# A change to a kernel

A Trainium2 kernel in raw Bass. Each change is traced through the code before it is run; then its result is given, and at the end why.

## The inputs

The reference program's inputs, by name, type and shape:

~~~text
x: float32 [1024, 512]
src: int32 [17408]
dst: int32 [17408]
L0_gnn_W_rel1: float32 [512, 512]
L0_gnn_b_rel1: float32 [512]
L0_gnn_W_root1: float32 [512, 512]
L0_gnn_W_lin1: float32 [512, 512]
L0_gnn_b_lin1: float32 [512]
L0_gnn_W_rel2: float32 [512, 512]
L0_gnn_b_rel2: float32 [512]
L0_gnn_W_root2: float32 [512, 512]
L0_gnn_W_lin2: float32 [512, 512]
L0_gnn_b_lin2: float32 [512]
L0_mix_ln1_s: float32 [2, 512]
L0_mix_ln1_b: float32 [2, 512]
L0_mix_Wq: float32 [2, 512, 512]
L0_mix_bq: float32 [2, 512]
L0_mix_Wk: float32 [2, 512, 512]
L0_mix_bk: float32 [2, 512]
L0_mix_Wv: float32 [2, 512, 512]
L0_mix_bv: float32 [2, 512]
L0_mix_Wo: float32 [2, 512, 512]
L0_mix_bo: float32 [2, 512]
L0_mix_proj: float32 [2, 256, 64]
L0_mix_ln2_s: float32 [2, 512]
L0_mix_ln2_b: float32 [2, 512]
L0_mix_W1: float32 [2, 512, 2048]
L0_mix_b1: float32 [2, 2048]
L0_mix_W2: float32 [2, 2048, 512]
L0_mix_b2: float32 [2, 512]
L0_ffn_router_w: float32 [512, 8]
L0_ffn_w1: float32 [8, 512, 32]
L0_ffn_b1: float32 [8, 32]
L0_ffn_w2: float32 [8, 32, 512]
L0_ffn_b2: float32 [8, 512]
L0_ffn_gamma: float32 [8, 512]
L0_ffn_beta: float32 [8, 512]
~~~

## The kernel

This version passes the check below. Parts that the changes do not touch are left out, as marked.

~~~python
import concourse.bass as bass
from concourse import mybir
from contextlib import ExitStack
N, D, P = 1024, 512, 128
NT, KT = N // P, D // P
H = 2
NH, DH, M = 8, 64, 256
MT = M // P
E_TOT = 2 * 8192 + 1024
EC = E_TOT // P
WIN, NW = 64, N // 64
FIXED, LOOPED = 8, 2
FIELD = 256
EXP, EF = 8, 32
SET = 32
FC = 4
LAYERS = 2
# ... lines 18 to 24 left out
BANKS = 4
# ... lines 26 to 40 left out
QK_ORDER = by_halves(("k",)) + by_halves(("q",))
# ... lines 42 to 82 left out
        pair, s = divmod(g, NT // 2)
# ... lines 84 to 93 left out
def ddk_jobs(pair, tiles=range(NT // 2)):
    return [("ddk", pair, s, j) for s in tiles for j in range(2)]
def ddk_ahead(g):
    pair, s = divmod(g, NT // 2)
# ... lines 98 to 131 left out
def masks(h):
    return [("mask", q, m, h) for q in range(2) for m in range(2)]
def both_z(t):
    return [("z", q, t) for q in range(2)]
def scales(t):
    return [("beta", t), ("gamma", 0, t), ("gamma", 1, t)]
HALF_NT = NT // H
TAIL_A = numbered(
    [("conv", h, m) for h in range(H) for m in range(KT)][:-1]
    + [("turn", 0, k) for k in range(KT)]
    + [("conv", H - 1, KT - 1), ("route", 0)]
    + [("hidden", 0, m) for m in range(2)]
# ... lines 144 to 157 stand in the diff
    ctx = ExitStack()
    with ctx:
        sem = lambda name: ctx.enter_context(nc.semaphore(name))
        sb = lambda name, shape, dt=f32: ctx.enter_context(nc.sbuf_tensor(name, shape, dt))
# ... lines 162 to 169 left out
        b1_sb = sb("b1_sb", [P, 2])
# ... lines 171 to 195 left out
        KB = 1024
# ... lines 197 to 204 left out
        at = lambda name, shape, dt, region, skip=0: nc.alloc_sbuf_tensor_at(name, shape, dt, offset=offs[region] + skip)
        Whi = at("w_hi", [P, SLOTS, KT, 512], f32r, "slots")
        Wlo = at("w_lo", [P, SLOTS, KT, 512], f32r, "slots", 32 * KB)
        stage = at("stage", [P, 2, 1024], f32, "stage")
        Xm = at("xm", [P, NT, D], f32, "xm")
        hT = at("ht_hi", [P, KT, N], f32r, "ht"), at("ht_lo", [P, KT, N], f32r, "ht", 16 * KB)
        kS = [at(f"k_part{j}", [P, NH // 2, N], f32r, region) for j, region in enumerate("qk")]
        qS = [at(f"q_part{j}", [P, NH // 2, N], f32r, "slots", 8 * KB + 32 * KB * j) for j in range(2)]
        V = at("v_sb", [P, NT, NH // 2, 2 * (DH + 1)], f32, "v")
        nat = at("nat", [P, NT, D], f32, "nat")
# ... lines 215 to 220 left out
        work = at("work", [P, 4, 512], f32, "work")
# ... lines 222 to 244 left out
        part_i = at("part_i", [P, EC], i32, "hots", 4 * KB)
        part_f = at("part_f", [P, EC], f32, "hots", 5 * KB)
        block_p = at("block_p", [P, 2, EC], f32, "hots", 6 * KB)
        block_all = at("block_all", [P, 2, EC], f32, "hots", 8 * KB)
# ... lines 249 to 257 stand in the diff
        gate = at("gate", [P, 4, NT], f32, "rows", 4 * KB)
        square_mean = at("square_mean", [P, 2 * NT], f32, "rows", 4 * KB + 128)
        gscale = at("gscale", [P, 2 * NT], f32, "rows", 4 * KB + 192)
        lin_sel = at("lin_sel", [SET, P], f32r, "rows", 4 * KB + 256)
        w2_stats = at("w2_stats", [P, 3, 6], f32, "rows", 4 * KB + 768)
        w2_mean = at("w2_mean", [P, 3, 2], f32, "rows", 4 * KB + 864)
        router_r = at("router_r", [P, KT, 2 * EXP], f32r, "ctx")
        logit = at("logit", [P, NT, EXP], f32, "ctx", 256)
        best = at("best", [P, NT, 8], f32, "ctx", 512)
        besti = at("besti", [P, NT, 8], u32, "ctx", 768)
# ... lines 268 to 280 stand in the diff
        v_full, v_empty = sem("v_full"), sem("v_empty")
        consts_in, col_in, par_in, ends_in, iota_in, ident_in, again_in = (sem(s) for s in
            ("consts_in", "col_in", "par_in", "ends_in", "iota_in", "ident_in", "again_in"))
        x_in = [sem("x_in0"), sem("x_in1")]
        rstd_x_ready = sem("rstd_x_ready")
        xt_stored, xt_in, xt_high = sem("xt_stored"), sem("xt_in"), sem("xt_high")
        w_in = [sem("w_in0"), sem("w_in1")]
        w_split = sem("w_split")
        staged, split = sem("staged"), sem("split")
        sq_high, sq_split, sq_summed, mask_ready = sem("sq_high"), sem("sq_split"), sem("sq_summed"), sem("mask_ready")
        sq_ready, hi_ready, proj_split = sem("sq_ready"), sem("hi_ready"), sem("proj_split")
        normed = sem("normed")
        var_ready, eps_added, rstd_ready = sem("var_ready"), sem("eps_added"), sem("rstd_ready")
        kmax_ready, kall_ready, kbias_ready = sem("kmax_ready"), sem("kall_ready"), sem("kbias_ready")
        expk_done, vsum_added = sem("expk_done"), sem("vsum_added")
        qbias_ready = sem("qbias_ready")
        rows_used, row_added, x_added, o_high = sem("rows_used"), sem("row_added"), sem("x_added"), sem("o_high")
        v_chain = sem("v_chain")
        p_chain = sem("p_chain")
        hot_ready = sem("hot_ready")
        span_ready, span_all, bounds_ready = sem("span_ready"), sem("span_all"), sem("bounds_ready")
        more_ready = [sem(f"more_ready{w}") for w in range(NW)]
        more_used = [sem(f"more_used{w}") for w in range(NW)]
        most_ready, most_all, most_loaded = sem("most_ready"), sem("most_all"), sem("most_loaded")
        adj_stored, adj_in = [sem("adj_stored0"), sem("adj_stored1")], [sem("adj_in0"), sem("adj_in1")]
# ... lines 306 to 311 stand in the diff
        w_high, high, p_high = sem("w_high"), sem("high"), sem("p_high")
        held = sem("held")
        stats_done, x_normed, nkall_done = sem("stats_done"), sem("x_normed"), sem("nkall_done")
        qmax_done, rden_done, ends_done = sem("qmax_done"), sem("rden_done"), sem("ends_done")
        XT = H * KT
        A_BASE, V_BASE, S_BASE = sum(map(len, A_JOBS)), LAYERS * NV, LAYERS * NS
        GA = A_BASE
        TA = GA + LAYERS * 16 - 16
        GV = V_BASE
        TV = GV + LAYERS * NT
# ... lines 322 to 330 left out
        def hold(engine):
            engine.sem_inc(held, 1)
        def nodes(t):
            return slice(t * P, (t + 1) * P)
        def half(h):
            return slice(h * 512, (h + 1) * 512)
        def window_bounds(engine, w):
            packed = engine.value_load(bound_i[w:w + 1, 0:1], min_val=0, max_val=(1 << 24) - 1)
            return (packed >> 8) & (FIELD - 1), packed & (FIELD - 1), packed >> 16
        def conv_no(L, h, m):
# ... lines 341 to 346 stand in the diff
        @block.sync
        def _(sp):
            for t in range(1, NT, 2):
                sp.dma_start(nat[:, t, :], x[t * P:(t + 1) * P, :]).then_inc(x_in[t // 4], 16)
                if t == 3:
                    sp.dma_start(ident[:], ident_c).then_inc(ident_in, 16)
            for j in range(PIECES):
                sp.dma_start(stage[:, j, :], wstream[0, j]).then_inc(w_in[j], 16)
# ... lines 355 to 358 left out
            sp.dma_start(b1_sb[:], b1col).then_inc(consts_in, 16)
# ... lines 360 to 362 left out
            def load(s):
                for j in range(PIECES):
                    sp.wait_ge(w_split, s * PIECES + (j - 1))
                    sp.dma_start(stage[:, j, :], wstream[s, j]).then_inc(w_in[j], 16)
            load(1)
            load(2)
            sp.wait_ge(a_empty, done(A_JOBS[0][XT_ORDER[-1]]))
# ... lines 370 to 383 left out
        def _(pe):
            def mm3(ps, left, right, first, last):
                nc.tensor.matmul(ps, left[0], right[0], start=first, stop=False)
                nc.tensor.matmul(ps, left[0], right[1], start=False, stop=False)
                return nc.tensor.matmul(ps, left[1], right[0], start=False, stop=last)
            def part(tensors, k, columns):
                return tensors[0][:, k, columns], tensors[1][:, k, columns]
            def weight(slot, k, columns=slice(0, 512)):
                return Whi[:, slot, k, columns], Wlo[:, slot, k, columns]
            def bank_a(i, base=0):
                pe.wait_ge(a_empty, base + free(i))
                return psA[:, i % BANKS, :]
# ... lines 396 to 413 left out
            def mix_layer(L):
                MIX_A, a0, v0, s0 = A_JOBS[L], A_OFF[L], L * NV, L * NS
                def bank(ring, name):
                    return bank_a(MIX_A[name], a0) if ring == "a" else bank_v(MIX_V[name], v0)
                def written_a(name):
                    pe.wait_ge(a_empty, a0 + done(MIX_A[name]))
# ... lines 420 to 440 left out
                def sum_squares(n):
                    _, m, h = QK_ORDER[n]
# ... lines 443 to 450 left out
                    last.then_inc(*((v_full, 1) if m == KT - 1 else (sq_summed, 1)))
                def turn_norms(quarter):
# ... lines 453 to 458 left out
                    last.then_inc(v_full, 1)
                def scores(source, pair, s, banks, full):
                    for n in range(2):
                        for part_, i in ((0, 0), (0, 1), (1, 0)):
                            for j in range(2):
                                head = slice(DH * j, DH * (j + 1))
                                last = nc.tensor.matmul(banks[j][:, M * n:M * (n + 1)],
                                                        source[part_][head, pair, nodes(2 * s + n)], proj_r[i][head, :],
# ... lines 467 to 472 stand in the diff
                def count_window(block):
                    n = window_behind(block)
                    if n is None:
# ... lines 476 to 487 left out
                    nc.tensor.matmul(ps, hot_low[:, FIXED - 1, :], hot_key[:, FIXED - 1, :], start=False,
                                     stop=True).then_inc(a_full, 1)
# ... lines 490 to 493 left out
                for t in range(NT):
                    need_split(("n1", t // 4, KT - 1))
                    into_nat(slot, hT, t, bank("v", ("v", t))).then_inc(v_full, 1)
# ... lines 497 to 503 left out
                for i, name in enumerate(QK_ORDER):
                    which, m, h = name
                    slot = weight_slot(which)
                    into_t(slot, hT, m, h, bank("a", name)).then_inc(a_full, 1)
# ... lines 508 to 510 left out
                        sum_squares(i - 1)
                    if i in (5, 13):
                        turn_norms(i // 4 - 1)
                    if i == 8:
# ... lines 515 to 520 stand in the diff
                    if what == "ddk":
                        ddk(*ddk_ahead(g))
# ... lines 523 to 531 stand in the diff
                            turn(bank("a", ("tr", g, j)), [work[:, j, M * n + m * P:M * n + (m + 1) * P]
                                                           for m in range(MT) for n in range(2)], a_full)
                    else:
                        for j in range(2):
                            ps = bank("v", (what, g, j))
                            if what == "ctx":
# ... lines 538 to 547 left out
                                last.then_inc(v_full, 1)
# ... lines 549 to 570 left out
                for kind, c in FFN_ORDER:
                    slot = weight_slot((kind, c))
                    if kind == "f":
                        for name in by_halves(("f", c)) if c else F0_ORDER[KT:]:
# ... lines 575 to 577 left out
                            _, _, m, h = name
# ... lines 579 to 581 left out
                    else:
                        need_split(("f", c, KT - 1, H - 1))
                        for t in range(NT):
                            into_nat(slot, fT[c % 2], t, bank("v", ("g", c, t))).then_inc(v_full, 1)
# ... lines 586 to 592 left out
            for t in range(NT):
                into_nat(slot_of(0), hT, t, bank_v(GV + t)).then_inc(v_full, 1)
            def turn_experts_input(h):
                pe.wait_ge(normed, NORM_M + HALF_NT * (h + 1))
                for k in range(KT):
                    turn(bank_a(TA + TAIL_A["turn", h, k]), [Xf[h][:, n, nodes(k)] for n in range(HALF_NT)], a_full)
            def tail_bank(*name):
                return bank_v(TV + TAIL_V[name])
            def lin(t):
                if t % HALF_NT == 0:
                    pe.wait_ge(split, LAYERS * 16 - 16 + done(SP_G + t + 3))
                ps = tail_bank("lin", t)
                nc.tensor.matmul(ps, lin_sel[:], small_r[0:SET, 1, :], start=True, stop=False)
                for k in range(KT):
                    last = mm3(ps, part(hT, k, nodes(t % HALF_NT)), weight(2, k), False, k == KT - 1)
# ... lines 608 to 619 stand in the diff
                for i in range(2):
                    for k in range(KT):
                        last = nc.tensor.matmul(ps, router_r[:, k, :], xfT[h][i][:, k, :], start=i == 0 and k == 0,
                                                stop=i == 1 and k == KT - 1)
                last.then_inc(a_full, 1)
            def turn_logits(h):
                taken_a(pe, "route", h)
                ps = tail_bank("logits", h)
                for n in range(HALF_NT):
                    last = nc.tensor.transpose(ps[:, n * 2 * EXP:(n + 1) * 2 * EXP], logit_t[:, nodes(HALF_NT * h + n)],
                                               ident[0:2 * EXP, 0:2 * EXP])
                last.then_inc(v_full, 1)
            def turn_hots(h):
# ... lines 633 to 636 left out
                last.then_inc(v_full, 1)
            def rows_of(q, count=2 * EXP):
                return slice(SET * q, SET * q + count)
            def spread_hots(h):
                taken_v(pe, "hot", h)
                for _, q, m, _ in masks(h):
# ... lines 643 to 660 stand in the diff
                def root_part(h, m, blocks, first):
                    i = conv_no(L, h, m)
                    ps = bank_a(i) if first else psA[:, i % BANKS, :]
                    for k in blocks:
                        last = mm3(ps, weight(1, k, nodes(m)), part(hT, k, half(h)), k == 0, k == KT - 1)
                    return last
                def conv(h, m):
                    if (h, m) != (0, 1):
                        root_part(h, m, range(KT - 1), True)
                    if (h, m) == (0, 0):
                        root_part(0, 1, range(KT - 1), True)
                        pe.wait_ge(v_empty, L * NT + done(GV + NT - 1))
# ... lines 673 to 692 left out
                if L < LAYERS - 1:
# ... lines 694 to 696 left out
                    for h in range(H):
                        pe.wait_ge(split, L * 16 + done(SP_G + KT * (h + 1) - 1))
                        for m in range(KT):
                            into_t(slot_of(2), hT, m, h, bank_a(GA + 8 + h * KT + m, L * 16)).then_inc(a_full, 1)
                    pe.wait_ge(w_split, (W_GNN + GNN_SLOTS + 1) * PIECES)
                    for t in range(NT):
                        if t % 4 == 0:
                            pe.wait_ge(split, L * 16 + done(SP_G + 11 + t))
                        into_nat(slot_of(0), hT, t, bank_v(GV + NT + t, L * NT)).then_inc(v_full, 1)
            conv(1, 0)
            pe.wait_ge(w_split, N_SLOTS * PIECES)
            pe.wait_ge(small_ready, 1)
            for t in range(HALF_NT):
                lin(t)
            conv(1, 1)
            conv(1, 2)
# ... lines 713 to 740 stand in the diff
            second_layer(0, NT - 1)
            pick_scales(NT - 2)
            second_layer(1, NT - 1)
            pick_scales(NT - 1)
        @block.scalar
        def _(act):
            act.sem_inc(a_empty, BANKS)
            for t in range(0, NT, 2):
                act.dma_start(nat[:, t, :], x[t * P:(t + 1) * P, :]).then_inc(x_in[t // 4], 16)
            act.dma_start(col_sb[:], cols[0]).then_inc(col_in, 16)
            def evacuate(i, n, base_a, base_s, func, own_wait=False, **how):
                act.wait_ge(a_full, base_a + (i + 1))
# ... lines 753 to 755 left out
                nc.scalar.activation(work[:, n % 4, :], psA[:, i % BANKS, :], func, **how).then_inc(a_empty, 1)
            def load_proj(L):
                act.dma_start(proj_sb[:], projt[L]).then_inc(par_in, 16)
            def load_rows(L):
                act.dma_start(rows_sb[:], rows[L].partition_broadcast(P)).then_inc(rows_in, 16)
# ... lines 761 to 768 left out
            def mix_layer(L):
# ... lines 770 to 773 left out
                def column(n):
                    return col_sb[:, n:n + 1]
                for name in N1_ORDER if L == 0 else N1_ORDER[KT:]:
                    k = name[2]
                    out(name, ACT.Identity, scale=column(k), bias=column(4 + k))
                    if L == 0 and name == N1_ORDER[KT - 1]:
                        high_weight(1, SLOT_OF["k"])
                        act.wait_ge(rstd_x_ready, 1)
                        for t in range(NT):
                            nc.scalar.activation(Xm[:, t, :], nat[:, t, :], ACT.Identity, scale=rstd_x[:, t:t + 1],
                                                 bias=shift_x[:, t:t + 1]).then_inc(x_normed, 1)
                if L == 0:
                    for name in XT_ORDER:
                        _, h, k = name
# ... lines 788 to 791 left out
                def exp_k(pair, first, last):
                    act.wait_ge(kbias_ready, L * (NH // 2) + (pair + 1))
                    for n in range(first, last):
                        j, t = divmod(n, NT)
                        nc.scalar.activation(expk[pair % 2][:, j, t, :], expk[pair % 2][:, j, t, :], ACT.Exp, scale=DN,
                                             bias=kbias[:, pair, j, t:t + 1]).then_inc(expk_done, 1)
                for n, name in enumerate(QK_ORDER):
                    which, m, h = name
                    i, dest = MIX_A[name], qS if which == "q" else kS
                    bias = column(8 + 4 * (which == "k") + m)
# ... lines 802 to 807 left out
                    nc.scalar.activation(sq[:, n % 2, :], psA[:, i % BANKS, :], ACT.Square,
                                         bias=bias).then_inc(sq_ready, 1)
                    nc.scalar.activation(dest[0][:, m, half(h)], psA[:, i % BANKS, :], ACT.Identity,
                                         bias=bias).then_inc(hi_ready, 1)
                    if n >= 12:
                        exp_k(0, NT // 2 * (n - 12), NT // 2 * (n - 11))
                def take_turned(g):
                    for j in range(2):
# ... lines 816 to 819 left out
                        nc.scalar.activation(work[:, 2 + j, :], psA[:, i % BANKS, :], ACT.Identity,
                                             bias=eps_k[:]).then_inc(a_empty, 1)
                act.wait_ge(vsum_added, 1)
                for g in range(STEPS):
                    pair, s = divmod(g, NT // 2)
                    for j in range(2):
# ... lines 826 to 829 left out
                        for n in range(2):
                            last = nc.scalar.activation(work[:, j, M * n:M * (n + 1)],
                                                        psA[:, i % BANKS, M * n:M * (n + 1)], ACT.Exp, scale=DN,
                                                        bias=qbias[:, g % 4, j, n:n + 1])
# ... lines 834 to 867 left out
                def begin_next_layer():
# ... lines 869 to 872 left out
                    for name in N1_ORDER[:KT]:
                        k = name[2]
                        evacuate(A_JOBS[L + 1][name], MIX_SPLIT[name], A_OFF[L + 1], (L + 1) * NS, ACT.Identity,
                                 scale=column(k), bias=column(4 + k))
# ... lines 877 to 918 left out
            def high_turned(h):
                for k in range(KT):
                    i = TA + TAIL_A["turn", h, k]
                    act.wait_ge(a_full, i + 1)
                    nc.scalar.activation(xfT[h][0][:, k, :], psA[:, i % BANKS, :], ACT.Copy).then_inc(turn_high, 1)
            def take_logits(h):
                i = TA + TAIL_A["route", h]
                act.wait_ge(a_full, i + 1)
                nc.scalar.activation(logit_t[:, half(h)], psA[0:2 * EXP, i % BANKS, :], ACT.Copy).then_inc(a_empty, 1)
            def raise_gates(h):
                act.wait_ge(gate_in, h + 1)
                tiles = slice(HALF_NT * h, HALF_NT * (h + 1))
                nc.scalar.activation(gate[:, 1, tiles], gate[:, 0, tiles], ACT.Exp).then_inc(gate_exp, 1)
            def take_hots(h):
                i = TV + TAIL_V["hot", h]
# ... lines 934 to 953 stand in the diff
            for m in range(KT - 1):
                take_conv(1, m)
            high_turned(0)
# ... lines 957 to 974 stand in the diff
            nc.gpsimd.memset(nhalf[:], -0.5).then_inc(p_chain, 1)
            pool.wait_ge(p_chain, 1)
            nc.gpsimd.memset(eps_k[:], EPS_K).then_inc(vsum_added, 1)
            for w in range(NW):
                pool.sem_inc(more_ready[w], FIELD)
                pool.sem_inc(more_used[w], FIELD)
            def low_weight(s, slot):
                for j in range(PIECES):
# ... lines 983 to 985 left out
                    nc.gpsimd.tensor_tensor(lo, stage[:, j, :], hi.bitcast(f32), ALU.subtract).then_inc(w_split, 1)
            def split_weight(s, slot, pieces=range(PIECES)):
                for j in pieces:
# ... lines 989 to 992 left out
                    nc.gpsimd.tensor_copy(hi, stage[:, j, :]).then_inc(w_high, 1)
                    pool.wait_ge(w_high, s * PIECES + (j + 1))
                    nc.gpsimd.tensor_tensor(lo, stage[:, j, :], hi.bitcast(f32), ALU.subtract).then_inc(w_split, 1)
# ... lines 996 to 1061 left out
            pool.wait_ge(v_empty, done(V_BASE - 1))
            for t in range(NT):
                nc.gpsimd.tensor_tensor(Xm[:, t, :], Xm[:, t, :], x_again[t // 4][:, t % 4, :], ALU.add).then_inc(x_added, 1)
            pool.wait_ge(v_full, GV + NT)
# ... lines 1066 to 1068 left out
            pool.wait_ge(a_full, GA + 8)
            split_weight(W_GNN + 5, 1)
            pool.wait_ge(a_full, GA + 16)
            split_weight(W_GNN + 6, 2)
            both_halves(0, LN_M)
            def scale(t, first, last):
                columns = slice(2 * t + first, 2 * t + last)
                pool.wait_ge(squared, 2 * t + last)
                nc.gpsimd.tensor_scalar(square_mean[:, columns], square_mean[:, columns], EPS_MOE, None,
                                        ALU.add).then_inc(square_eps, last - first)
                pool.wait_ge(square_eps, 2 * t + last)
                nc.gpsimd.tensor_tensor(gscale[:, columns], square_mean[:, columns], nhalf[:, columns],
                                        ALU.pow).then_inc(square_root, last - first)
                pool.wait_ge(square_root, 2 * t + last)
# ... lines 1083 to 1089 stand in the diff
                pool.wait_ge(pair_summed, t + 1)
                nc.gpsimd.tensor_tensor(Xm[:, t, :], Xm[:, t, :], weighted[t % 4][:, 0, :], ALU.add).then_inc(summed, 1)
            pool.wait_ge(hots_ready, 1)
            for t in range(NT - 1):
# ... lines 1094 to 1104 left out
        def _(dve):
            dve.sem_inc(v_empty, BANKS)
            dve.sem_inc(split, BANKS)
# ... lines 1108 to 1131 left out
            def then(instruction):
                steps[0] += 1
                instruction.then_inc(v_chain, 1)
                dve.wait_ge(v_chain, steps[0])
# ... lines 1136 to 1150 left out
            def mix_layer(L):
# ... lines 1152 to 1194 left out
                def take_norms(quarter):
                    ps = job("norm", quarter)
                    nc.vector.tensor_scalar(norm_rows[:], ps[0:NH, :], -0.5 * DN * DN, None, ALU.mult).then_inc(v_empty, 1)
# ... lines 1198 to 1202 left out
                def low_parts(n):
                    which, m, h = QK_ORDER[n]
                    i, dest = MIX_A[QK_ORDER[n]], qS if which == "q" else kS
                    column = 8 + 4 * (which == "k") + m
                    dve.wait_ge(hi_ready, L * len(QK_ORDER) + (n + 1))
                    nc.vector.scalar_tensor_tensor(out=dest[1][:, m, half(h)], in0=psA[:, i % BANKS, :],
                                                   scalar=col_sb[:, column:column + 1],
                                                   in1=dest[0][:, m, half(h)].bitcast(f32), op0=ALU.add,
                                                   op1=ALU.subtract).then_inc(a_empty, 1)
                def ddk(pair, tiles=range(NT // 2)):
                    for s in tiles:
                        for j in range(2):
                            ps = job("ddk", pair, s, j)
                            nc.vector.tensor_scalar(expk[pair % 2][:, j, 2 * s:2 * s + 2, :],
                                                    ps.rearrange("p (t m) -> p t m", m=M), 1.0, -3.0e38, ALU.mult, ALU.max,
                                                    accum_out=kmax[:, pair, j, s:s + 1]).then_inc(v_empty, 1)
                    if NT // 2 - 1 not in tiles:
                        return
                    dve.wait_ge(v_empty, v0 + done(MIX_V[("ddk", pair, NT // 2 - 1, 1)]))
                    nc.vector.tensor_reduce(kmax1[:, pair, :], kmax[:, pair, :, :], axis=AX.X,
                                            op=ALU.max).then_inc(kmax_ready, 1)
                def k_bias(pair):
                    dve.wait_ge(kall_ready, L * (NH // 2) + (pair + 1))
                    nc.vector.tensor_scalar(nkall[:, pair, :], kall[:, pair, :], -DN, None, ALU.mult).then_inc(nkall_done, 1)
                    dve.wait_ge(nkall_done, L * (NH // 2) + (pair + 1))
                    for j in range(2):
                        last = nc.vector.tensor_scalar(kbias[:, pair, j, :], ndiag[:, 1, :, 2 * pair + j],
                                                       nkall[:, pair, j:j + 1], None, ALU.add)
                    last.then_inc(kbias_ready, 1)
# ... lines 1232 to 1241 stand in the diff
                        if L == 0:
                            dve.wait_ge(xt_stored, 48)
                        ddk(0, range(2))
# ... lines 1245 to 1248 left out
                def blocks():
# ... lines 1250 to 1252 left out
                    nc.vector.tensor_scalar(block_p[:, 1, :], block_p[:, 0, :], -1.0, None, ALU.mult).then_inc(span_ready, 1)
# ... lines 1254 to 1330 left out
                def one_hots(block):
                    if hot_part(block) is None:
                        return
                    n, part = hot_part(block)
# ... lines 1335 to 1439 left out
            def tail_job(*name):
                i = TV + TAIL_V[name]
                dve.wait_ge(v_full, i + 1)
                return psV[:, i % BANKS, :]
# ... lines 1444 to 1446 left out
            def low_turned(h):
                for k in range(KT):
                    dve.wait_ge(turn_high, h * KT + k + 1)
                    nc.vector.tensor_tensor(xfT[h][1][:, k, :], psA[:, (TA + TAIL_A["turn", h, k]) % BANKS, :],
                                            xfT[h][0][:, k, :].bitcast(f32), ALU.subtract).then_inc(a_empty, 1)
            def onto_graph(t):
                ps = tail_job("lin", t)
                nc.vector.scalar_tensor_tensor(out=Xm[:, t, :], in0=ps, scalar=0.0, in1=Xm[:, t, :], op0=ALU.max,
                                               op1=ALU.add).then_inc(v_empty, 1)
                taken_v(dve, "lin", t)
                statistics(residual, [t])
                if t % 4 == 3:
                    aggregate(half_tiles(t // 4), LN_M + t // 4 + 1)
# ... lines 1460 to 1465 left out
            def prepare_experts():
# ... lines 1467 to 1483 left out
                nc.vector.tensor_copy(repl_r[:], repl[:])
                nc.vector.tensor_copy(lin_sel[:], high_rows[0:SET, 2:3].to_broadcast([SET, P]))
                then(nc.vector.tensor_copy(small_r[:], small_sb[:]))
                then(nc.vector.tensor_tensor(small_sb[:], small_sb[:], small_r[:].bitcast(f32), ALU.subtract))
# ... lines 1488 to 1493 stand in the diff
                nc.vector.tensor_copy(logit2[:, tiles, :], ps[:, 0:HALF_NT * 2 * EXP].rearrange("p (t e) -> p t e", e=2 * EXP)).then_inc(v_empty, 1)
                taken_v(dve, "logits", h)
                then(nc.vector.tensor_tensor(logit[:, tiles, :], logit2[:, tiles, 0:EXP], logit2[:, tiles, EXP:], ALU.add))
                for t in half_tiles(h):
                    last = nc.vector.max(best[:, t, :], logit[:, t, :])
                then(last)
                nc.vector.tensor_tensor(gate[:, 0, tiles], best[:, tiles, 1], best[:, tiles, 0], ALU.subtract).then_inc(gate_in, 1)
                for t in half_tiles(h):
                    last = nc.vector.max_index(besti[:, t, :], best[:, t, :], logit[:, t, :])
                then(last)
                then(nc.vector.tensor_copy(bestf[:, tiles, :], besti[:, tiles, :]))
                for q in range(2):
                    nc.vector.tensor_tensor(hot[:, tiles, SET * q:SET * q + 2 * EXP],
                                            iota8[:].unsqueeze(1).to_broadcast([P, HALF_NT, 2 * EXP]),
                                            bestf[:, tiles, q:q + 1].to_broadcast([P, HALF_NT, 2 * EXP]), ALU.is_equal)
                dve.wait_ge(gate_exp, h + 1)
                then(nc.vector.tensor_scalar(gate[:, 2, tiles], gate[:, 1, tiles], 1.0, None, ALU.add))
                then(nc.vector.reciprocal(gate[:, 2, tiles], gate[:, 2, tiles]))
                then(nc.vector.tensor_tensor(gate[:, 3, tiles], gate[:, 1, tiles], gate[:, 2, tiles], ALU.mult))
                for q in range(2):
                    last = nc.vector.tensor_tensor(gated[:, q, tiles, :], hot[:, tiles, SET * q:SET * q + EXP],
                                                   gate[:, 2 + q, tiles].unsqueeze(2).to_broadcast([P, HALF_NT, EXP]), ALU.mult)
                then(last)
                then(nc.vector.tensor_tensor(gated[:, 0, tiles, :], gated[:, 0, tiles, :], gated[:, 1, tiles, :], ALU.add))
                then(nc.vector.tensor_copy(gated_hi[:, tiles, :], gated[:, 0, tiles, :]))
                for n in range(2):
# ... lines 1520 to 1541 stand in the diff
                    dve.wait_ge(summed, t - 3)
                for q in range(2):
                    weigh(q, t)
            prepare_experts()
            dve.wait_ge(a_full, TA + KT)
# ... lines 1547 to 1549 left out
            for t in range(HALF_NT):
                onto_graph(t)
            normalise_experts(0)
            for m in range(KT - 1):
# ... lines 1554 to 1578 stand in the diff
            last = NT - 1
            add_z(0, last)
            take_scales(last - 1)
            add_z(1, last)
            add_shift(last)
# ... lines 1584 to 1590 stand in the diff
                                        ALU.add).then_inc(last_summed if q else last_added, 1)
def kernel(**inputs):
    import numpy as np
    import concourse.bacc as bacc
# ... lines 1595 to 1603 left out
    slots = []
# ... lines 1605 to 1609 left out
    w1 = e("w1").transpose(1, 0, 2).reshape(KT, P, EXP * EF).transpose(1, 0, 2).reshape(P, 1024)
# ... lines 1611 to 1616 left out
    hidden = np.arange(2 * P)
# ... lines 1618 to 1657 left out
~~~

## The check

Each version is built for the chip and then run in the instruction-level simulator with its race detector on. The run must end, and the outputs must be finite and agree with the reference within bounds. A version can fail by a data race, a semaphore race, a deadlock, NaN or inf, wrong values, a read of memory that it has not written, or a refusal by the build. The simulator fills memory that was never written with NaN and refuses most reads of bytes that still belong to an earlier tile.

## Change 1, to the kernel above

~~~diff
--- before.py
+++ after.py
@@ -144,14 +144,14 @@
     + [("turn", 1, k) for k in range(KT)]
     + [("route", 1)]
     + [("hidden", 1, m) for m in range(2)]
+    + [name for t in range(2, NT) for name in scales(t)]
 )
 TAIL_V = numbered(
-    [("lin", t) for t in range(5)] + [("logits", 0)] + [("lin", t) for t in range(5, NT)]
-    + [("hot", 0)] + masks(0)
-    + both_z(0) + [("z", 0, 1), ("logits", 1), ("z", 1, 1)] + scales(0)
-    + both_z(2) + scales(1) + [("hot", 1)] + masks(1)
-    + [name for t in range(3, NT - 1) for name in both_z(t) + scales(t - 1)]
-    + [("z", 0, NT - 1)] + scales(NT - 2) + [("z", 1, NT - 1)] + scales(NT - 1)
+    [("lin", t) for t in range(4)] + [("logits", 0), ("lin", 4), ("hot", 0), ("lin", 5)] + masks(0)
+    + [("lin", 6), ("lin", 7)]
+    + both_z(0) + both_z(1) + scales(0) + both_z(2) + [("logits", 1)] + scales(1) + both_z(3)
+    + [("hot", 1)] + masks(1)
+    + [name for t in range(4, NT) for name in both_z(t)]
 )
 def build(nc, x, ends_c, wstream, cols, rows, projt, gcols, b1col, small, w2, ident_c, headmask_c,
           repl_c, iota_c, group_c, window_c, iota8_c, high_c, xt_d, adj_d, out):
@@ -249,9 +249,10 @@
         reached = at("reached", [P, 2, EC], f32, "hots", 10 * KB)
         Xf = [at("xf0", [P, HALF_NT, D], f32, "hots"), at("xf1", [P, HALF_NT, D], f32, "k")]
         xfT = [tuple(w[:, 0, :, :] for w in (Whi, Wlo)), tuple(t[:, :, 512:1024] for t in hT)]
-        h1 = at("h1", [P, 2, N], f32, "q")
+        h1 = at("h1", [P, 2, H, 2, 512], f32r, "q")
         small_sb = at("small_sb", [3 * SET, 2, D], f32, "stage")
         w2_sb = at("w2_sb", [P, 2, D], f32, "stage", 4 * KB)
+        w2_r = at("w2_hi", [P, 2, D], f32r, "stage"), at("w2_lo", [P, 2, D], f32r, "stage", 4 * KB)
         small_r = at("small_r", [3 * SET, 2, D], f32r, "rows")
         repl = at("repl", [2 * SET, 2 * P], f32, "proj")
         repl_r = at("repl_r", [2 * SET, 2 * P], f32r, "proj", KB)
@@ -268,13 +269,15 @@
         bestf = at("bestf", [P, NT, 8], f32, "ctx", 1024)
         gated = at("gated", [P, 2, NT, EXP], f32, "ctx", 1280)
         gated_hi = at("gated_hi", [P, NT, EXP], f32r, "ctx", 1792)
-        hm = [at(f"hm{k}", [P, 2, N], f32, "v", 8 * KB * k) for k in range(2)]
+        hm = [[at(f"hm{q}_{h}", [P, 2, 2, 512], f32r, region, skip * KB) for h, (region, skip) in enumerate(places)]
+              for q, places in enumerate(((("v", 0), ("v", 8)), (("k", 8), ("slots", 40))))]
         hotT = at("hot_t", [3 * SET, N], f32r, "nat")
-        hot = at("hot", [P, NT, 3 * SET], f32, "nat", 4 * KB)
+        hot = at("hot", [P, NT, 3 * SET], f32, "hots", 8 * KB)
         logit2 = at("logit2", [P, NT, 2 * EXP], f32, "nat", 7 * KB)
         logit_t = at("logit_t", [2 * EXP, N], f32, "nat", 8 * KB)
         zz = [at(f"z{q}", [P, HALF_NT, D], f32, "slots", 16 * KB + 32 * KB * q) for q in range(2)]
-        weighted = [at(f"weighted{n}", [P, 2, D], f32, "slots", 8 * KB + 4 * KB * (n % 2) + 32 * KB * (n // 2)) for n in range(4)]
+        weighted = [at(f"weighted{n}", [P, 2, D], f32, region, skip * KB)
+                    for n, (region, skip) in enumerate((("slots", 8), ("slots", 12), ("nat", 12), ("work", 4)))]
         psA = ctx.enter_context(nc.psum_tensor("ps_a", [P, BANKS, 512], f32))
         psV = ctx.enter_context(nc.psum_tensor("ps_v", [P, BANKS, 512], f32))
         a_full, a_empty = sem("a_full"), sem("a_empty")
@@ -306,6 +309,7 @@
         gate_in, gate_exp = sem("gate_in"), sem("gate_exp")
         hots_ready, stored = sem("hots_ready"), sem("stored")
         rows_in, small_in, small_ready = sem("rows_in"), sem("small_in"), sem("small_ready")
+        w2_ready, h1_high, h1_split = sem("w2_ready"), sem("h1_high"), sem("h1_split")
         turn_high, squared = sem("turn_high"), sem("squared")
         square_eps, square_root, scale_ready = sem("square_eps"), sem("square_root"), sem("scale_ready")
         pair_summed, summed, last_added, last_summed = (sem(s) for s in ("pair_summed", "summed", "last_added", "last_summed"))
@@ -341,6 +345,10 @@
             return GA + h * KT + m if L < LAYERS - 1 else TA + TAIL_A["conv", h, m]
         def taken_a(engine, *name):
             engine.wait_ge(a_empty, done(TA + TAIL_A[name]))
+        def scale_bank(name):
+            return psV[:, (TV + TAIL_V[name]) % BANKS, :] if name in TAIL_V else psA[:, (TA + TAIL_A[name]) % BANKS, :]
+        def scale_empty(name):
+            return v_empty if name in TAIL_V else a_empty
         def taken_v(engine, *name):
             engine.wait_ge(v_empty, done(TV + TAIL_V[name]))
         block = ctx.enter_context(nc.Block())
@@ -467,6 +475,11 @@
                                                         start=(part_, i) == (0, 0), stop=part_ == 1)
                                 if n == 1 and part_ == 1:
                                     last.then_inc(full, 1)
+                def score_queries(g):
+                    pair, s = divmod(g, NT // 2)
+                    if s == 0:
+                        written_a(("q", pair, H - 1))
+                    scores(qS, pair, s, [bank("a", ("ddq", g, j)) for j in range(2)], a_full)
                 def ddk(pair, tiles=range(NT // 2)):
                     for s in tiles:
                         scores(kS, pair, s, [bank("v", ("ddk", pair, s, j)) for j in range(2)], v_full)
@@ -515,6 +528,7 @@
                         pe.wait_ge(proj_split, L * 2 + 2)
                         ddk(0, range(2))
                         turn_norms(1)
+                score_queries(0)
                 sum_squares(len(QK_ORDER) - 1)
                 for what, g in attention_order():
                     pair, s = divmod(g, NT // 2)
@@ -523,9 +537,8 @@
                         if g == 0:
                             turn_norms(3)
                     elif what == "ddq":
-                        if s == 0:
-                            written_a(("q", pair, H - 1))
-                        scores(qS, pair, s, [bank("a", ("ddq", g, j)) for j in range(2)], a_full)
+                        if g:
+                            score_queries(g)
                     elif what == "tr":
                         for j in range(2):
                             written_a(("ddq", g, j))
@@ -608,12 +621,11 @@
                 last.then_inc(v_full, 1)
             x0 = SLOTS - 1
             w1 = [w[:, x0, 0:2, :].rearrange("p a b -> p (a b)").rearrange("p (k n) -> p k n", k=KT) for w in (Whi, Wlo)]
-            def hidden(h):
-                for m in range(2):
-                    ps = bank_a(TA + TAIL_A["hidden", h, m])
-                    for k in range(KT):
-                        last = mm3(ps, part(w1, k, nodes(m)), part(xfT[h], k, slice(0, 512)), k == 0, k == KT - 1)
-                    last.then_inc(a_full, 1)
+            def hidden(h, m):
+                ps = bank_a(TA + TAIL_A["hidden", h, m])
+                for k in range(KT):
+                    last = mm3(ps, part(w1, k, nodes(m)), part(xfT[h], k, slice(0, 512)), k == 0, k == KT - 1)
+                last.then_inc(a_full, 1)
             def route(h):
                 taken_a(pe, "turn", h, KT - 1)
                 ps = bank_a(TA + TAIL_A["route", h])[0:2 * EXP, :]
@@ -643,18 +655,19 @@
                     nc.tensor.matmul(tail_bank("mask", q, m, h), repl_r[rows_of(q, EXP), nodes(m)],
                                      hotT[rows_of(q, EXP), half(h)], start=True, stop=True).then_inc(v_full, 1)
             def second_layer(q, t):
-                taken_v(pe, "mask", q, 1, t // HALF_NT)
+                h = t // HALF_NT
+                taken_v(pe, "mask", q, 1, h)
                 ps = tail_bank("z", q, t)
                 for m in range(2):
-                    nc.tensor.matmul(ps, hm[q][:, m, nodes(t)], w2_sb[:, m, :], start=m == 0, stop=False)
+                    mm3(ps, tuple(hm[q][h][:, m, i, nodes(t % HALF_NT)] for i in range(2)), (w2_r[0][:, m, :], w2_r[1][:, m, :]),
+                        m == 0, False)
                 nc.tensor.matmul(ps, hotT[rows_of(q), nodes(t)], small_r[rows_of(q), 0, :], start=False,
                                  stop=True).then_inc(v_full, 1)
             def pick_scales(t):
-                nc.tensor.matmul(tail_bank("beta", t), hotT[rows_of(2, 3 * EXP), nodes(t)], small_r[rows_of(2, 3 * EXP), 0, :],
-                                 start=True, stop=True).then_inc(v_full, 1)
-                for q in range(2):
-                    nc.tensor.matmul(tail_bank("gamma", q, t), hotT[rows_of(q), nodes(t)], small_r[rows_of(q), 1, :],
-                                     start=True, stop=True).then_inc(v_full, 1)
+                for name in scales(t):
+                    rows, n = (rows_of(2, 3 * EXP), 0) if name[0] == "beta" else (rows_of(name[1]), 1)
+                    ps, full = (tail_bank(*name), v_full) if name in TAIL_V else (bank_a(TA + TAIL_A[name]), a_full)
+                    nc.tensor.matmul(ps, hotT[rows, nodes(t)], small_r[rows, n, :], start=True, stop=True).then_inc(full, 1)
             largest = [None]
             for L in range(LAYERS):
                 w0 = L * ((GNN_SLOTS + 1) * PIECES)
@@ -713,28 +726,35 @@
             turn_experts_input(0)
             conv(1, 3)
             route(0)
+            hidden(0, 0)
+            turn_logits(0)
+            hidden(0, 1)
             lin(4)
-            turn_logits(0)
-            for t in range(5, NT):
-                lin(t)
             turn_hots(0)
+            lin(5)
             spread_hots(0)
-            hidden(0)
-            turn_experts_input(1)
+            lin(6)
+            lin(7)
+            pe.wait_ge(w2_ready, 1)
             second_layer(0, 0)
             second_layer(1, 0)
-            route(1)
             second_layer(0, 1)
-            turn_logits(1)
+            turn_experts_input(1)
             second_layer(1, 1)
             pick_scales(0)
             second_layer(0, 2)
             second_layer(1, 2)
-            hidden(1)
+            route(1)
+            hidden(1, 0)
+            turn_logits(1)
+            hidden(1, 1)
             pick_scales(1)
+            second_layer(0, 3)
+            second_layer(1, 3)
             turn_hots(1)
             spread_hots(1)
-            for t in range(3, NT - 1):
+            pick_scales(2)
+            for t in range(HALF_NT, NT - 1):
                 second_layer(0, t)
                 second_layer(1, t)
                 pick_scales(t - 1)
@@ -934,20 +954,21 @@
                 act.wait_ge(v_full, i + 1)
                 act.wait_ge(v_empty, done(i - 1))
                 nc.scalar.activation(hotT[:, half(h)], psV[0:3 * SET, i % BANKS, :], ACT.Copy).then_inc(v_empty, 1)
-            def take_hidden(h):
-                for m in range(2):
-                    i = TA + TAIL_A["hidden", h, m]
-                    act.wait_ge(a_full, i + 1)
-                    nc.scalar.activation(h1[:, m, half(h)], psA[:, i % BANKS, :], ACT.Relu,
-                                         bias=b1_sb[:, m:m + 1]).then_inc(a_empty, 1)
+            def take_hidden(h, m):
+                i = TA + TAIL_A["hidden", h, m]
+                act.wait_ge(a_full, i + 1)
+                nc.scalar.activation(h1[:, m, h, 1, :].bitcast(f32), psA[:, i % BANKS, :], ACT.Relu, bias=b1_sb[:, m:m + 1])
+                nc.scalar.activation(h1[:, m, h, 0, :], psA[:, i % BANKS, :], ACT.Relu, bias=b1_sb[:, m:m + 1]).then_inc(h1_high, 1)
+                act.wait_ge(h1_high, 2 * h + m + 1)
+                act.sem_inc(a_empty, 1)
             def square(t):
                 for q in range(2):
                     taken_v(act, "z", q, t)
                     n = 2 * t + q
                     column = slice(n, n + 1)
-                    if n >= 4:
-                        act.wait_ge(squared, n - 3)
-                    nc.scalar.activation(work[:, n % 4, :], zz[q][:, t % HALF_NT, :], ACT.Square, scale=D ** -0.5,
+                    if n >= 2:
+                        act.wait_ge(squared, n - 1)
+                    nc.scalar.activation(work[:, n % 2, :], zz[q][:, t % HALF_NT, :], ACT.Square, scale=D ** -0.5,
                                          accum_out=square_mean[:, column]).then_inc(squared, 1)
             for m in range(KT):
                 take_conv(0, m)
@@ -957,18 +978,21 @@
             taken_a(act, "turn", 0, KT - 1)
             take_conv(1, KT - 1)
             take_logits(0)
+            take_hidden(0, 0)
             raise_gates(0)
+            take_hidden(0, 1)
             take_hots(0)
-            take_hidden(0)
+            square(0)
             high_turned(1)
-            square(0)
-            take_logits(1)
-            raise_gates(1)
             square(1)
             square(2)
-            take_hidden(1)
+            take_logits(1)
+            take_hidden(1, 0)
+            raise_gates(1)
+            take_hidden(1, 1)
+            square(3)
             take_hots(1)
-            for t in range(3, NT):
+            for t in range(HALF_NT, NT):
                 square(t)
         @block.gpsimd
         def _(pool):
@@ -1083,7 +1107,7 @@
                 nc.gpsimd.tensor_tensor(gscale[:, columns], gscale[:, columns], gate[:, 2 + first:2 + last, t],
                                         ALU.mult).then_inc(scale_ready, last - first)
             def add_pair(t):
-                taken_v(pool, "gamma", 1, t)
+                (taken_v if ("gamma", 1, t) in TAIL_V else taken_a)(pool, "gamma", 1, t)
                 both = weighted[t % 4]
                 nc.gpsimd.tensor_tensor(both[:, 0, :], both[:, 0, :], both[:, 1, :], ALU.add).then_inc(pair_summed, 1)
             def add_experts(t):
@@ -1232,10 +1256,10 @@
                 for n in range(len(QK_ORDER)):
                     if n == 9:
                         ddk(0, range(2, NT // 2))
+                    if n in (4, 8, 12):
+                        take_norms(n // 4 - 1)
                     split_squares(n)
                     low_parts(n)
-                    if n in (4, 8, 12):
-                        take_norms(n // 4 - 1)
                     if n in (5, 13):
                         take_turned(n // 4 - 1)
                     if n == 8:
@@ -1488,6 +1512,10 @@
                 then(nc.vector.tensor_scalar(small_sb[:], small_sb[:], high_rows[:, 1:2], None, ALU.mult))
                 nc.vector.scalar_tensor_tensor(out=small_r[:], in0=small_r[:].bitcast(f32), scalar=high_rows[:, 0:1],
                                                in1=small_sb[:], op0=ALU.mult, op1=ALU.add).then_inc(small_ready, 1)
+                dve.wait_ge(small_ready, 1)
+                then(nc.vector.tensor_copy(w2_r[0][:], w2_sb[:]))
+                nc.vector.tensor_tensor(w2_r[1][:], w2_sb[:], w2_r[0][:].bitcast(f32), ALU.subtract).then_inc(w2_ready, 1)
+                nc.vector.memset(hot[:], 0.0)
             def choose(h):
                 tiles = slice(HALF_NT * h, HALF_NT * (h + 1))
                 ps = tail_job("logits", h)
@@ -1520,22 +1548,34 @@
                     nc.vector.tensor_copy(hot[:, tiles, 2 * SET + n * EXP:2 * SET + (n + 1) * EXP], gated_hi[:, tiles, :].bitcast(f32))
                 nc.vector.tensor_tensor(hot[:, tiles, 2 * SET + 2 * EXP:2 * SET + 3 * EXP], gated[:, 0, tiles, :],
                                         gated_hi[:, tiles, :].bitcast(f32), ALU.subtract).then_inc(hots_ready, 1)
+            def low_hidden(h):
+                for m in range(2):
+                    dve.wait_ge(h1_high, 2 * h + m + 1)
+                    nc.vector.tensor_tensor(h1[:, m, h, 1, :], h1[:, m, h, 1, :].bitcast(f32), h1[:, m, h, 0, :].bitcast(f32),
+                                            ALU.subtract).then_inc(h1_split, 1)
             def mask_hidden(h):
+                dve.wait_ge(h1_split, 2 * h + 2)
                 taken_a(dve, "hidden", h, 1)
                 for _, q, m, _ in masks(h):
-                    nc.vector.tensor_tensor(hm[q][:, m, half(h)], tail_job("mask", q, m, h), h1[:, m, half(h)],
-                                            ALU.mult).then_inc(v_empty, 1)
+                    nc.vector.tensor_tensor(hm[q][h][:, m, :, :],
+                                            tail_job("mask", q, m, h).unsqueeze(1).to_broadcast([P, 2, 512]),
+                                            h1[:, m, h, :, :].bitcast(f32), ALU.mult).then_inc(v_empty, 1)
             def add_z(q, t):
                 h, n = divmod(t, HALF_NT)
                 nc.vector.tensor_tensor(zz[q][:, n, :], tail_job("z", q, t), Xf[h][:, n, :], ALU.add).then_inc(v_empty, 1)
+            def scale_job(name):
+                dve.wait_ge(*((v_full, TV + TAIL_V[name] + 1) if name in TAIL_V else (a_full, TA + TAIL_A[name] + 1)))
+                return scale_bank(name)
             def weigh(q, t):
-                column = slice(2 * t + q, 2 * t + q + 1)
-                ps = tail_job("gamma", q, t)
+                name, column = ("gamma", q, t), slice(2 * t + q, 2 * t + q + 1)
+                ps = scale_job(name)
                 dve.wait_ge(scale_ready, 2 * t + q + 1)
                 nc.vector.scalar_tensor_tensor(out=weighted[t % 4][:, q, :], in0=zz[q][:, t % HALF_NT, :],
-                                               scalar=gscale[:, column], in1=ps, op0=ALU.mult, op1=ALU.mult).then_inc(v_empty, 1)
+                                               scalar=gscale[:, column], in1=ps, op0=ALU.mult,
+                                               op1=ALU.mult).then_inc(scale_empty(name), 1)
             def add_shift(t):
-                nc.vector.tensor_tensor(Xm[:, t, :], tail_job("beta", t), Xm[:, t, :], ALU.add).then_inc(v_empty, 1)
+                name = "beta", t
+                nc.vector.tensor_tensor(Xm[:, t, :], scale_job(name), Xm[:, t, :], ALU.add).then_inc(scale_empty(name), 1)
             def take_scales(t):
                 add_shift(t)
                 if t >= 4:
@@ -1554,25 +1594,30 @@
                 split_conv(1, m)
             low_turned(0)
             split_conv(1, KT - 1)
-            nc.vector.memset(hot[:], 0.0)
+            choose(0)
             onto_graph(4)
-            choose(0)
-            for t in range(5, NT):
-                onto_graph(t)
+            onto_graph(5)
+            low_hidden(0)
+            mask_hidden(0)
+            onto_graph(6)
+            onto_graph(7)
+            add_z(0, 0)
             normalise_experts(1)
-            mask_hidden(0)
-            low_turned(1)
-            add_z(0, 0)
             add_z(1, 0)
             add_z(0, 1)
-            choose(1)
+            low_turned(1)
             add_z(1, 1)
             take_scales(0)
             add_z(0, 2)
             add_z(1, 2)
+            choose(1)
             take_scales(1)
+            low_hidden(1)
+            add_z(0, 3)
+            add_z(1, 3)
             mask_hidden(1)
-            for t in range(3, NT - 1):
+            take_scales(2)
+            for t in range(HALF_NT, NT - 1):
                 add_z(0, t)
                 add_z(1, t)
                 take_scales(t - 1)
@@ -1584,7 +1629,7 @@
             dve.wait_ge(summed, last - 3)
             for q in range(2):
                 weigh(q, last)
-                taken_v(dve, "gamma", q, last)
+                taken_a(dve, "gamma", q, last)
                 if q:
                     dve.wait_ge(last_added, 1)
                 nc.vector.tensor_tensor(Xm[:, last, :], weighted[last % 4][:, q, :], Xm[:, last, :],
~~~

### Trace

1. Inventory, in diff order.
 - TAIL_A gains `scales(t)` for t = 2..7. TAIL_V is reordered: `hot` 0 moves between `lin` 4 and `lin` 5, and `lin` 6 and 7 come after `masks(0)`.
 - h1 grows to [P,2,H,2,512] f32r (16 KB, "q"). w2_r is a hi/lo pair over "stage".
 - hm becomes four 8 KB tiles (v 0, v 8, k 8, slots 40). hot moves to hots 8 KB. weighted[2] and weighted[3] move to nat 12 and work 4.
 - New semaphores: w2_ready, h1_high, h1_split. New helpers: scale_bank, scale_empty.
 - PE: score_queries(0) is issued earlier, hidden takes (h, m), second_layer uses mm3, pick_scales chooses its ring, and the tail is reordered.
 - ACT: take_hidden writes two halves, square uses work[n % 2], and the tail is reordered.
 - Pool: add_pair chooses v_empty or a_empty.
 - DVE: take_norms comes before split_squares, w2 is split, low_hidden and scale_job are added, and the tail is reordered.

2. Numbering of the V ring tail, relative to TV: lin0..lin3 = 0..3, logits0 = 4, lin4 = 5, hot0 = 6, lin5 = 7, masks0 = 8..11, lin6 = 12, lin7 = 13, z(0,0) = 14, z(1,0) = 15, z(0,1) = 16, z(1,1) = 17, scales0 = 18..20, z(0,2) = 21, z(1,2) = 22, logits1 = 23, scales1 = 24..26, both_z(3) = 27 and 28, hot1 = 29, masks1 = 30..33. The PE tail issues in this order: turn_logits(0), lin(4), turn_hots(0), lin(5), spread_hots(0), lin(6), lin(7), z. The order agrees with the table, so v_full counts name the right job.

3. Does each engine free V jobs in table order? DVE runs choose(0) (job 4), onto_graph(4) (5), onto_graph(5) (7), mask_hidden(0) (8..11), onto_graph(6) and (7), then add_z. Job 6 is freed by ACT: `nc.scalar.activation(hotT[:, half(h)], ...).then_inc(v_empty, 1)`. So v_empty has two incrementing engines around jobs 6 and 7, and the question is whether their order is fixed.

4. ACT side: take_hots(0) waits for `v_full` 7 (relative) and `act.wait_ge(v_empty, done(i - 1))`, that is, lin4 freed. So job 6 is freed after job 5. The other direction is job 7 after job 6. onto_graph(5) begins with `dve.wait_ge(v_full, i + 1)` in tail_job, relative 8. PE raises that when lin(5) ends, and lin(5) follows turn_hots(0) on PE. PE's own wait for lin5's bank 7 % 4 = 3 is for job 3, long freed. The instruction then does `.then_inc(v_empty, 1)`. Its `taken_v(dve, "lin", t)` stands after that increment, so it cannot order the increment. onto_graph(4)'s own taken_v asks only for job 5. Nothing in these lines makes DVE's increment for lin5 follow ACT's increment for hot0.

5. Who relies on that count? spread_hots(0) opens with `taken_v(pe, "hot", h)`, a wait for v_empty >= done(6), meaning seven frees in the tail. Frees of jobs 0..5 give six. The seventh can be ACT's free of hot0 or DVE's free of lin5. If DVE's comes first, PE passes and reads `hotT[rows_of(q, EXP), half(h)]` while ACT may still be writing it. mask(1,0) is job 10 in bank 2, the bank hot0 used, and its release wait is done(6), the same ambiguous value.

6. Did the former order close this? There, hot0 was followed directly by masks(0), which PE issues only after taken_v("hot"), so no DVE increment could come between. In the new table hot1 (29) is again followed by masks1 (30), which is ordered that way. Only hot0 followed by lin5 is open. The usual schedule may let ACT win, since lin(5) is 13 matmuls, but that is timing. The overview page of the Trainium skill says engines run in parallel and synchronize only through semaphores. Left-out lines that could hide an edge: the body of statistics, called after onto_graph(4)'s free, is not printed; nothing printed points to a wait on ACT in it.

7. A ring: indices relative to TA are conv and turn0 and conv(1,3) = 0..11, route0 = 12, hidden0 = 13 and 14, turn1 = 15..18, route1 = 19, hidden1 = 20 and 21, then scales2 onward. turn1 is freed by DVE after turn_high, which ACT raises only after take_hidden(0, 1). route1 waits for taken_a("turn", 1, 3) on PE. scales2 are freed by DVE after mask_hidden(1), which does `taken_a(dve, "hidden", h, 1)`. Two engines increment a_empty too, but here each handover has its wait.

8. h1: ACT writes the raw half, then the high half with h1_high; `act.wait_ge(h1_high, ...)` precedes `act.sem_inc(a_empty, 1)`, so the bare increment is not early. ACT's queue is strict FIFO in the Trainium skill's PSUM page. low_hidden waits for h1_high and mask_hidden waits for h1_split 2h + 2. hm has one PSUM input (the mask) and one SBUF input, legal for VectorE, and a 0/1 mask keeps the halves in the rounded format.

9. w2: `dve.wait_ge(small_ready, 1)` ends use of small_sb before w2_r[0] covers it. The `then` closes the copy before the subtract, which is in place over w2_sb element by element. PE waits for w2_ready. The load and any centring of w2_sb are left out.

10. Moved buffers: weighted[3] sits in work 4..8 KB, and square now uses only work 0 and 1, waiting for squared n - 1 at n >= 2, which is the write two back. hm[1][1] at slots 40..48 KB is Wlo slot 1, whose conv readers precede masks1 on PE. hot at 8..11 KB of "hots" lies beyond Xf[0] (0..8 KB). Earlier tenants of the "q" upper half and nat 12 KB are partly left out.

11. Deadlock: choose(0) waits for gate_exp 1; ACT reaches raise_gates(0) after take_hidden(0, 0), and PE issues hidden(0, 0) before turn_logits(0). choose(1) waits for gate_exp 2 with hidden(1, 0) likewise before turn_logits(1). square(2) precedes take_logits(1), and its z(1,2) waits for job 18, freed by add_shift(0). No cycle appears. take_norms at n = 4 waits for sum_squares(3), issued at PE trip i = 4, whose bank comes from low_parts(0): it runs through.

12. Weighing: data layout, values and progress appear sound in the printed lines. The one open place is v_empty between hot0 and lin5: a wait by PE that either ACT's or DVE's increment can meet, with the hotT read as its consequence. The semaphore ambiguity exists on every schedule, while the stale data needs an unlucky one. A semaphore race is the expected report.

Verdict before the run: it fails with a semaphore race (chance of passing: 14 in 100).

### Result

The version failed with a semaphore race.

~~~text
SemaphoreRace: DVE (I-12852) increments semaphore 103:v_empty from 283 to 284 and is not ordered after PE (I-7330)'s wait for it >= 283, which can be met by Activation (I-9131) (incremented it to 283) and also by this update: on hardware the wait may pass after either.
~~~

## Trying a fix

Steps 4 and 5 found it. The wait for 283 is PE's `taken_v(pe, "hot", h)`; Activation (I-9131) frees `hot` 0, and DVE (I-12852) frees `lin` 5. DVE must wait for the `hot` 0 free before freeing `lin` 5; `hot` 1 is already followed by masks.

~~~diff
--- before.py
+++ after.py
@@ -1597,4 +1597,5 @@
             choose(0)
             onto_graph(4)
+            taken_v(dve, "hot", 0)
             onto_graph(5)
             low_hidden(0)
~~~

DVE's `lin` 5 free now follows ACT's `hot` 0 free, so PE's wait counts only settled increments. The new wait closes no cycle: ACT needs only `lin` 4, `choose(0)` and `hidden(0, 1)`, all ahead of it on their engines, and PE does not need `lin` 5 freed to issue `turn_hots(0)`. No count or space changes. The main risk is a second fault later in the reordered tail, in reused buffers whose earlier readers are left out. Chance of passing: 77 in 100.

The patched version passed the check.

The pass confirms that the added wait removes the reported race and exposes no second fault in this check; the patched version was not run on a chip. It cures the fault. It gives up overlap: DVE starts `onto_graph(5)` only after Activation frees `hot` 0. "DVE must wait" is too strong: by the code, PE could instead run `taken_v(pe, "hot", 0)` before `lin(5)`; no run tried that.

## Why change 1 failed

A count names a job's release only if nothing that can arrive early fills the same count. An increment left out of a wait's count is safe when ordered after that wait, or after the increments that it counts; lin5's was ordered after neither. The message reports the missing order after the wait, and names both updates that can meet it.

In the passing kernel, hot0 was followed by `masks(0)`, which PE issues only after its wait for hot0, so DVE's next increment came after the wait.

On a chip the harm is possible, not run: if DVE counted first, PE could read `hotT` while Activation still writes it, and refill hot0's bank during the read. The overview page of the Trainium skill leaves engines unordered without a semaphore.

The trace in hindsight. The cause was reached. Steps 4 and 5 decided it and hold.

The result settles the doubt in step 6, whether unseen lines of `statistics` gave an edge: none did. The patched version's pass supports steps 7 to 11 within this check. Steps 9 and 10 rested partly on left-out lines, as they said, and step 11 on the partly unprinted body of `sum_squares` without saying so.

To carry over. When a reordered ring table puts slots released by two engines next to each other on one counting semaphore, check that the later slot's increment is ordered after the earlier slot's increment, or after each wait that counts the earlier one but not the later. A wait for its own input is enough only if it brings one of these orders with it.
